# A change to a kernel

A Trainium2 kernel in Tile for eight cores. Each change is traced through the code before it is run; then its result is given, and at the end why.

## The inputs

From the reference program:

~~~python
kernel_name = 'mk_decoder_postln_d1_seqx_r8_91e4fd'
~~~

The reference program's inputs, by name, type and shape, before any split over the cores:

~~~text
x: bfloat16 [64, 64, 256]
ctx_2048: bfloat16 [64, 64, 256]
L0_attn_W_Q: bfloat16 [16, 256, 16]
L0_attn_W_K: bfloat16 [16, 256, 16]
L0_attn_W_V: bfloat16 [16, 256, 16]
L0_attn_W_G: bfloat16 [256, 256]
L0_attn_W_O: bfloat16 [256, 256]
L0_attn_gn_weight: bfloat16 [256]
L0_attn_gn_bias: bfloat16 [256]
L0_xattn_Wq: bfloat16 [256, 256]
L0_xattn_Wk: bfloat16 [64, 256]
L0_xattn_Wv: bfloat16 [64, 256]
L0_xattn_Wfc: bfloat16 [256, 256]
L0_xattn_bfc: bfloat16 [256]
L0_ffn_w1: bfloat16 [1024, 256]
L0_ffn_b1: bfloat16 [1024]
L0_ffn_w2: bfloat16 [256, 1024]
L0_ffn_b2: bfloat16 [256]
~~~

## The kernel

This version passes the check below.

~~~python
from contextlib import ExitStack
import ml_dtypes
import numpy as np
from concourse import bass, mybir
from concourse.libnrt import PhysicalAddress
from concourse.replica_groups import get_dma_mask_from_physical, logical_to_physical_core_id
BF = mybir.dt.bfloat16
FP = mybir.dt.float32
ALU = mybir.AluOpType
ACT = mybir.ActivationFunctionType
AX = mybir.AxisListType
ET = mybir.EngineType
SHIFT = 20.0
CORES = ("core_a", "core_b", "hbm")
def input_shard_spec():
    return {
        "x": (CORES, None, None),
        "ctx_2048": (CORES, None, None),
        "L0_ffn_w1": (CORES, None),
        "L0_ffn_w2": (None, CORES),
    }
def _tables():
    S, d, nh = 64, 16, 16
    half = d // 2
    f = np.float64
    xscale = (np.arange(0, d, 2, dtype=f) + 0.4 * d) / (1.4 * d)
    pos = np.arange(S, dtype=f)
    scale = xscale[None, :] ** (pos[:, None] / 64)
    inv = 1.0 / 10000.0 ** (np.arange(half, dtype=f) / half)
    sinu = pos[:, None] * inv[None, :]
    sin, cos = np.sin(sinu), np.cos(sinu)
    gam = 1.0 - np.exp(np.linspace(np.log(1.0 / 32), np.log(1.0 / 64), nh))
    sgn = np.where(np.arange(d) % 2 == 0, -1.0, 1.0)
    dup = lambda t: np.repeat(t, 2, axis=-1)
    out = np.zeros((128, 4, 2, S))
    for c in range(2):
        for nl in range(8):
            n = c * 8 + nl
            rows = slice(nl * 16, nl * 16 + 16)
            gq = (gam[n] ** pos)[:, None]
            gk = (gam[n] ** (-pos))[:, None]
            out[rows, 0, c] = (dup(cos * scale) * gq).T
            out[rows, 1, c] = (dup(sin * scale) * gq * sgn).T
            out[rows, 2, c] = (dup(cos / scale) * gk).T
            out[rows, 3, c] = (dup(sin / scale) * gk * sgn).T
    return out.reshape(128, 512)
def _consts():
    p = np.arange(128)
    ident = np.eye(128)
    blk = (p[:, None] // 16 == p[None, :] // 16) / 16.0
    causal = (np.arange(64)[None, :] >= (p % 64)[:, None]).astype(float)
    par = (p[:, None] // 16) % 2 == np.arange(2)[None, :]
    quad = (p[:, None] // 8) % 4 == np.arange(4)[None, :]
    pad = np.zeros((128, 2))
    cen = (np.eye(256) - 1.0 / 256).reshape(128, 512)
    return np.concatenate([ident, blk, causal, par, quad, pad, _tables(), cen], axis=1).astype(ml_dtypes.bfloat16)
C_HEAD = 328
C_TAB = 840
C_END = 1352
ORDER = """
msk_::0:0 xt0::0:0 xte0:A:0:0 rl0::0:0 xt1::1:0 rr1:G:0:0 xte1:D:0:0 xpkc0::2:0 rr0:A:0:0 xmkc0::0:0 rl1::0:0
xpks0::3:0 xpkc1::0:0 g0::1:0 ga0::0:0 xmks0::0:0 g1::2:0 ga1::0:0 kka0:G:0:0 xpqs0::3:0 xpqc0::1:0 tbl::0:0
kzm0:G:0:0 kv::2:0 xmkc1::0:0 wvp::0:0 xpks1::0:0 kve:A:0:0 xmqs0::0:0 xpqs1::3:0 xmqc0::0:0 ct1::1:0 s_00::0:0
wvs::0:0 wfr:A:0:0 xmks1::0:0 vt::2:0 s_01::1:0 xmqs1::0:0 vte::0:0 m00::0:0 ct0::0:0 v0::3:0 cte1:A:0:0
xpqc1::2:0 kvd:G:0:0 kka1:G:0:0 cte0:A:0:0 ve0:A:0:0 v1::1:0 ve1:A:0:0 kxp0::0:0 m01::0:0 kzm1:G:0:0 y0::3:0
ysq0::0:0 xmqc1::0:0 s_11::0:0 kxp1::2:0 wop::0:0 kxe0:A:0:0 s_10::1:0 gn0::1:0 m11::0:0 wos1:G:0:0 kxe1:A:0:0
vxp::0:0 gnl0::0:0 oa0::2:0 m10::0:0 y1::1:0 yga0::0:0 gya0::0:0 wos0:G:0:0 vb_::3:0 vbe::0:0 vxe:A:0:0
ysq1::0:0 ob0::0:0 gn1::0:0 ab_::0:0 oa1::3:0 yga1::0:0 lsq01::0:0 lv01::1:0 gnl1::0:0 gya1::0:0 wxp::0:0
ll01::0:0 wxe:D:0:0 ob1::0:0 wfp::1:0 lsq11::0:0 kzp0::0:0 lx01::0:0 xq0::0:0 cc1::0:0 kzp1::0:0 x1ba0::0:0
lv11::2:0 xqe0:D:0:0 t1::0:0 ll11::0:0 xs11::0:0 t2::0:0 wfe:D:0:0 lx11::0:0 t3::0:0 xe_11::0:0 xs01::1:0
t40::0:0 xe_01::0:0 t41::0:0 xq1::2:0 xs00::0:0 xe_00::0:0 x1ba1::0:0 xs10::1:0 xqe1:D:0:0 xe_10::0:0 t5::1:0
xs21::0:0 xe_21::0:0 xv0::3:0 xs20::1:0 t6:D:0:0 xr0::0:0 xv1::0:0 xe_20::0:0 xr1::0:0 fa0::0:0 xs31::0:0
xo0::2:0 xs30::1:0 fb0::1:0 xoe0:D:0:0 xe_31::0:0 xv2::3:0 fc0::0:0 xe_30::0:0 cc2::0:0 xf0::0:0 exo::0:0
xv3::2:0 xr2::0:0 cond0::1:0 lsq02::0:0 lv02::1:0 xr3::0:0 xo1::3:0 fa1::0:0 ll02::0:0 xoe1:D:0:0 fb1::2:0
fc1::0:0 lx02::0:0 xf1::1:0 cond1::3:0 lsq12::0:0 lv12::3:0 ll12::0:0 tbg::0:0 fu02::2:0 fu00::0:0 lx12::0:0
fg00::0:0 fu01::3:0 fg01::0:0 fg02::0:0 fu10::1:0 fu03::0:0 fd00::0:0 fd01::0:0 fd02::0:0 fg03::0:0 x2ba0::0:0
x2ba1::0:0 fg10::0:0 fd03::0:0 ba01::0:0 fu11::3:0 fg11::0:0 fu12::2:0 fu13::0:0 ba00::0:0 fd10::1:0 bp_01::0:0
bn01::0:0 bp_00::0:0 bn00::0:0 ex0::0:0 fg12::0:0 fe10::1:0 fe11::0:0 fg13::0:0 fd11::0:0 fe12::0:0 fe13::0:0
fd12::0:0 tbl3::0:0 ba11::0:0 fd13::0:0 bl1::0:0 ba10::0:0 bn11::0:0 bl0::0:0 bn10::0:0 ex1::0:0
"""
def kernel(tc, ins, outs):
    nc = tc.nc
    V, A, G, PE = nc.vector, nc.scalar, nc.gpsimd, nc.tensor
    groups = [list(range(8))]
    cdram = nc.inline_tensor(_consts(), name="ktab")
    out = outs[0]
    with (
        tc.sbuf_pool(name="sb", bufs=1) as sb,
        tc.psum_pool(name="psc", bufs=1) as psc,
        tc.psum_pool(name="pmm", bufs=1) as pmm,
        tc.manual_schedule(engines={ET.PE, ET.Activation, ET.DVE, ET.Pool, ET.SP}),
    ):
        cur = ["", 0, 0]
        def mm(shape, dt=FP):
            t = pmm.tile(shape, dt, name="mmt", tag=f"mm{cur[1]}")
            if cur[2]:
                flat = t[:].rearrange("p a b -> p (a b)") if len(shape) == 3 else t[:]
                for _ in range(cur[2]):
                    PE.matmul(flat, wz[:, 0:128], wz[:], start=True, stop=True)
            return t
        def sc():
            t = psc.tile([128, 2, 512], FP, name="sct", tag=f"sc{cur[1]}")
            for _ in range(cur[2]):
                PE.matmul(t[:, 0, :], wz[:, 0:128], wz[:], start=True, stop=True)
            return t
        def T(name, shape, dt=BF):
            return sb.tile(shape, dt, name=name)
        def rows2(key):
            return ins[key][:, :].rearrange("(c p) e -> p c e", p=128)
        def heads_src(name):
            return ins["L0_attn_" + name][:, :, :].rearrange("n (p c) d -> p n (c d)", c=2)
        xn = T("xn", [128, 4, 256])
        con = T("con", [128, C_END])
        w1n = T("w1n", [128, 256])
        w2n = T("w2n", [128, 2, 128])
        wk = T("wk", [128, 16, 2, 16])
        wq = T("wq", [128, 16, 2, 16])
        wv = T("wv", [128, 16, 2, 16])
        wg = T("wg", [128, 2, 256])
        cn = T("cn", [128, 4, 256])
        wkv = T("wkv", [128, 256])
        wo = T("wo", [128, 2, 256])
        wxq = T("wxq", [128, 2, 256])
        wfc = T("wfc", [128, 2, 256])
        vrow = T("vrow", [16, 128])
        xsrc = ins["x"][:, :, :].rearrange("b s h -> (b s) h").rearrange("(t p) h -> p t h", p=128)
        flat = "p n c d -> p n (c d)"
        nc.sync.dma_start(out=xn[:, 0:2, :], in_=xsrc[:, 0:2, :])
        nc.scalar.dma_start(out=con[:, 0:C_HEAD], in_=cdram[:, 0:C_HEAD])
        nc.sync.dma_start(out=xn[:, 2:4, :], in_=xsrc[:, 2:4, :])
        A.preload_act_table_set("silu_and_others")
        nc.scalar.dma_start(out=wk[:].rearrange(flat), in_=heads_src("W_K"))
        G.dma_start(out=w1n[:], in_=ins["L0_ffn_w1"][:, :])
        nc.sync.dma_start(out=con[:, C_HEAD:C_TAB], in_=cdram[:, C_HEAD:C_TAB])
        nc.sync.dma_start(out=wq[:].rearrange(flat), in_=heads_src("W_Q"))
        G.dma_start(out=w2n[:], in_=rows2("L0_ffn_w2"))
        nc.sync.dma_start(out=wg[:], in_=ins["L0_attn_W_G"][:, :].rearrange("(p c) e -> p c e", c=2))
        nc.sync.dma_start(out=wv[:].rearrange(flat), in_=heads_src("W_V"))
        nc.sync.dma_start(out=cn[:], in_=ins["ctx_2048"][:, :, :].rearrange("b s h -> (b s) h").rearrange("(t p) h -> p t h", p=128))
        nc.sync.dma_start(out=wkv[0:64, :], in_=ins["L0_xattn_Wk"][:, :])
        nc.sync.dma_start(out=wkv[64:128, :], in_=ins["L0_xattn_Wv"][:, :])
        nc.sync.dma_start(out=con[:, C_TAB:C_END], in_=cdram[:, C_TAB:C_END])
        nc.sync.dma_start(out=wo[:], in_=rows2("L0_attn_W_O"))
        nc.sync.dma_start(out=wxq[:], in_=rows2("L0_xattn_Wq"))
        nc.sync.dma_start(out=wfc[:], in_=ins["L0_xattn_Wfc"][:, :].rearrange("(p c) e -> p c e", c=2))
        for key, lo, n in (("L0_ffn_b1", 0, 8), ("L0_attn_gn_weight", 8, 2), ("L0_attn_gn_bias", 10, 2), ("L0_xattn_bfc", 12, 2), ("L0_ffn_b2", 14, 2)):
            G.dma_start(out=vrow[lo:lo + n, :], in_=ins[key][:].rearrange("(c p) -> c p", p=128))
        ident = con[:, 0:128]
        blk = con[:, 128:256]
        causal = con[:, 256:320]
        tab = con[:, C_HEAD:C_TAB].rearrange("p (k c s) -> p k c s", k=4, c=2)
        cen = con[:, C_TAB:C_END].rearrange("p (c e) -> p c e", c=2)
        wz = T("wz", [128, 512])
        V.memset(wz[:], 0.0)
        ones = T("ones", [128, 128])
        V.memset(ones[:], 1.0 / 256)
        onec = T("onec", [128, 1])
        V.memset(onec[:], 1.0)
        onef = T("onef", [128, 128], FP)
        V.memset(onef[:], 1.0)
        onerow = T("onerow", [1, 128])
        V.memset(onerow[:], 1.0)
        eps = T("eps", [128, 1], FP)
        V.memset(eps[:], 1e-5)
        shf = T("shf", [128, 1], FP)
        V.memset(shf[:], -SHIFT)
        mhalf = T("mhalf", [128, 1], FP)
        V.memset(mhalf[:], -0.5)
        onesb = T("onesb", [128, 128])
        V.memset(onesb[:], 1.0)
        vb = T("vb", [128, 8, 8, 32])
        V.memset(vb[:], 0.0)
        vx = T("vx", [128, 8, 8, 2, 9])
        V.memset(vx[:], 0.0)
        for j in range(2):
            V.memset(vx[64 * j:64 * j + 64, :, :, j, 8:9], 1.0)
        wps = mm([128, 512])
        for _ in range(6):
            PE.matmul(wps[:], wz[:, 0:128], wz[:], start=True, stop=True)
        msk = T("msk", [128, 6], FP)
        par, quad = msk[:, 0:2], msk[:, 2:6]
        ab = T("ab", [128, 2], FP)
        aball = T("aball", [128, 8, 2], FP)
        xT = T("xT", [128, 2, 512])
        cT = T("cT", [128, 2, 512])
        kz = T("kz", [128, 2, 8, 2, 64])
        qc = T("qc", [128, 2, 512])
        qs = T("qs", [128, 2, 512])
        kc = T("kc", [128, 2, 512])
        ks = T("ks", [128, 2, 512])
        kk = T("kk", [128, 2, 512])
        gate = T("gate", [128, 2, 512])
        ret = T("ret", [128, 2, 4, 8, 64])
        gy = T("gy", [128, 2, 512])
        yg = T("yg", [128, 2, 512])
        x1T = T("x1T", [128, 2, 512])
        x1b = T("x1b", [128, 2, 512])
        x2T = T("x2T", [128, 2, 512])
        sq = T("sq", [128, 3, 2, 512])
        rs = T("rs", [128, 3, 2, 512], FP)
        rb = T("rb", [128, 3, 2, 512])
        wvc = T("wvc", [128, 2, 256])
        wow = T("wow", [128, 2, 256])
        wob = T("wob", [128, 2, 256])
        wkvT = T("wkvT", [128, 2, 128])
        wkd = T("wkd", [128, 2, 8, 4, 8])
        wxqT = T("wxqT", [128, 2, 256])
        wfcT = T("wfcT", [128, 2, 256])
        kx = T("kx", [128, 2, 512])
        kzx = T("kzx", [128, 2, 8, 4, 64])
        vecf = T("vecf", [128, 16], FP)
        bfcc = T("bfcc", [128, 2], FP)
        def HS(hf):
            return slice(hf * 256, hf * 256 + 256)
        P = {}
        atoms = {}
        def at(fn, *args):
            atoms[fn.__name__ + "".join(str(a) for a in args)] = lambda: fn(*args)
        def cp(dst, src):
            (V.tensor_copy if cur[0] == "D" else A.copy)(dst, src)
        def proj(w, src, hf):
            ps = mm([128, 2, 256])
            for co in range(2):
                for c in range(2):
                    PE.matmul(ps[:, co, :], w[:, c, co * 128:(co + 1) * 128], src[:, c, HS(hf)], start=(c == 0), stop=(c == 1))
            return ps
        def transp4(src, hf, strided):
            ps = mm([128, 2, 256], BF)
            for tt in range(2):
                s = src[:, 2 * hf + tt, :]
                s = s.rearrange("p (m c) -> p c m", c=2) if strided else s.rearrange("p (c m) -> p c m", c=2)
                for c in range(2):
                    PE.transpose(ps[:, c, tt * 128:(tt + 1) * 128], s[:, c, :], ident)
            return ps
        def msk_():
            V.tensor_copy(msk[:], con[:, 320:326])
        def xt(hf):
            P["xt", hf] = transp4(xn, hf, True)
        def xte(hf):
            cp(xT[:, :, HS(hf)], P["xt", hf][:])
        wkk, wkr, wqq, wqr = (T(n, [128, 2, 256]) for n in ("wkk", "wkr", "wqq", "wqr"))
        def rl(k):
            t, w = ((wkk, wk), (wqq, wq))[k]
            V.tensor_copy(t[:].rearrange("p c (n d) -> p n c d", d=16), w[:])
        def rr(k):
            t, w = ((wkr, wk), (wqr, wq))[k]
            for c in range(2):
                (G.tensor_copy if cur[0] == "G" else A.copy)(
                    t[:, c, :].rearrange("p (n m two) -> p n m two", m=8, two=2),
                    w[:, :, c, :].rearrange("p n (m two) -> p n m two", two=2)[:, :, :, ::-1],
                )
        XP = {"kc": (kc, wkk, 2), "ks": (ks, wkr, 3), "qc": (qc, wqq, 0), "qs": (qs, wqr, 1)}
        def xp(k, hf):
            P[k, hf] = proj(XP[k][1], xT, hf)
        def tabm(k, dst, src, hf):
            V.tensor_tensor(
                dst.rearrange("p c (b s) -> p c b s", s=64),
                src.rearrange("p c (b s) -> p c b s", s=64),
                tab[:, k, :, :].unsqueeze(2).broadcast_to([128, 2, 4, 64]),
                ALU.mult,
            )
        def xm(k, hf):
            tabm(XP[k][2], XP[k][0][:, :, HS(hf)], P[k, hf][:], hf)
        xev = T("xev", [128, 4, 2, 256])
        def xe(k, hf):
            A.copy(xev[:, XP[k][2], :, :], P[k, hf][:])
        def xm2(k, hf):
            tabm(XP[k][2], XP[k][0][:, :, HS(hf)], xev[:, XP[k][2], :, :], hf)
        def kka(hf):
            (G if cur[0] == "G" else V).tensor_tensor(kk[:, :, HS(hf)], kc[:, :, HS(hf)], ks[:, :, HS(hf)], ALU.add)
        def kzm(hf):
            for v in range(2):
                args = (kz[:, :, hf * 4:hf * 4 + 4, v, :], kk[:, :, HS(hf)].rearrange("p c (b s) -> p c b s", s=64), par[:, v:v + 1])
                if cur[0] == "G":
                    G.tensor_scalar(*args, 1.0, ALU.mult, ALU.mult)
                else:
                    V.tensor_scalar(*args, None, ALU.mult)
        def g(hf):
            P["g", hf] = proj(wg, xT, hf)
        def ga(hf):
            A.activation(gate[:, :, HS(hf)], P["g", hf][:], ACT.Silu)
        def tbl():
            P["tab"] = "e"
            A.preload_act_table_set("natural_log_exp_and_others")
        def wvp():
            vm = T("vm", [128, 32], FP)
            V.tensor_reduce(out=vm[:], in_=wv[:].rearrange("p n c d -> p (n c) d"), axis=AX.X, op=ALU.add)
            vm2 = T("vm2", [128, 16, 2])
            V.tensor_scalar(vm2[:].rearrange("p n c -> p (n c)"), vm[:], 1.0 / 16, None, ALU.mult)
            P["vm2"] = vm2
        def wvs():
            G.tensor_tensor(
                wvc[:].rearrange("p c (n d) -> p n c d", d=16), wv[:],
                P["vm2"][:].unsqueeze(3).broadcast_to([128, 16, 2, 16]), ALU.subtract)
        def v(hf):
            pV = mm([128, 4, 128])
            P["v", hf] = pV
            for b in range(4):
                for c in range(2):
                    for u in range(2):
                        PE.matmul(
                            pV[64 * u:64 * u + 64, b, :],
                            xT[:, c, hf * 256 + b * 64:hf * 256 + b * 64 + 64],
                            wvc[:, c, :].rearrange("p (q two d) -> p q two d", two=2, d=16)[:, :, u, :],
                            start=(c == 0), stop=(c == 1),
                        )
        def ve(hf):
            pV = P["v", hf]
            for u in range(2):
                cp(vb[64 * u:64 * u + 64, hf * 4:hf * 4 + 4, :, 16 * u:16 * u + 16], pV[64 * u:64 * u + 64, :, :].rearrange("p b (q d) -> p b q d", d=16))
        def s_(hf, rp):
            ps = sc()
            P["s", hf, rp] = ps
            for b in range(4):
                for c in range(2):
                    tok = slice(hf * 256 + b * 64, hf * 256 + b * 64 + 64)
                    for i, q in enumerate((qc, qs)):
                        for r in (2 * rp, 2 * rp + 1):
                            rows = slice(32 * r, 32 * r + 32)
                            o = ps[:, r % 2, (b * 2 + c) * 64:(b * 2 + c) * 64 + 64]
                            lw = kz[rows, c, hf * 4 + b, :, :].rearrange("p a k -> p (a k)")
                            PE.matmul(o, lw, q[rows, c, tok], start=(i == 0), stop=(i == 1), tile_position=(32 * r, 0))
        def m(hf, rp):
            V.tensor_tensor(
                ret[:, hf, 2 * rp:2 * rp + 2, :, :].rearrange("p r k s -> p (r k) s"),
                P["s", hf, rp][:].rearrange("p r (k s) -> p (r k) s", s=64),
                causal.unsqueeze(1).broadcast_to([128, 16, 64]),
                ALU.mult,
            )
        def y(hf):
            pY = mm([128, 2, 256])
            P["y", hf] = pY
            for rp in range(2):
                for c in range(2):
                    for b in range(4):
                        for r in (2 * rp, 2 * rp + 1):
                            PE.matmul(pY[32 * r:32 * r + 32, c, b * 64:b * 64 + 64], vb[:, hf * 4 + b, c * 4 + r, :], ret[:, hf, r, b * 2 + c, :], start=True, stop=True, tile_position=(0, 32 * r))
        def ysq(hf):
            A.activation(sq[:, 0, :, HS(hf)], P["y", hf][:], ACT.Square)
        def yga(hf):
            V.tensor_tensor(yg[:, :, HS(hf)], P["y", hf][:], gate[:, :, HS(hf)], ALU.mult)
        def gn(hf):
            pv = mm([128, 2, 256])
            P["gn", hf] = pv
            for c in range(2):
                PE.matmul(pv[:, c, :], blk, sq[:, 0, c, HS(hf)], start=True, stop=True)
        def gnl(hf):
            hs = HS(hf)
            A.activation(rs[:, 0, :, hs], P["gn", hf][:], ACT.Ln, bias=eps[:])
            A.activation(rb[:, 0, :, hs], rs[:, 0, :, hs], ACT.Exp, scale=-0.5)
        def gya(hf):
            hs = HS(hf)
            V.tensor_tensor(gy[:, :, hs], yg[:, :, hs], rb[:, 0, :, hs], ALU.mult)
        vecb = T("vecb", [128, 16])
        def vt():
            pt = mm([128, 16], BF)
            P["vt"] = pt
            PE.transpose(pt[:], vrow[:], ident[0:16, 0:16])
        def vte():
            A.copy(vecb[:], P["vt"][:])
            A.copy(vecf[:], vecb[:])
        def vb_():
            pb = mm([128, 1])
            P["vb"] = pb
            for c in range(2):
                PE.matmul(pb[:], ones[:], vecb[:, 12 + c:13 + c], start=(c == 0), stop=(c == 1))
        def vbe():
            V.tensor_tensor(bfcc[:], vecf[:, 12:14], P["vb"][:].broadcast_to([128, 2]), ALU.subtract)
        def wop():
            om = T("om", [128, 2], FP)
            V.tensor_reduce(out=om[:], in_=wo[:], axis=AX.X, op=ALU.add)
            om2 = T("om2", [128, 2], FP)
            V.tensor_scalar(om2[:], om[:], 1.0 / 256, None, ALU.mult)
            P["om2"] = om2
            nb = T("nb", [128, 4], FP)
            P["nb"] = nb
            V.scalar_tensor_tensor(nb[:].rearrange("p (k c) -> p k c", k=2), om[:].unsqueeze(1).broadcast_to([128, 2, 2]), -1.0 / 256, vecf[:, 8:12].rearrange("p (k c) -> p k c", k=2), ALU.mult, ALU.mult)
        def wos(k):
            om2 = P["om2"]
            for c in range(2):
                t = (wow, wob)[k]
                j = 8 + 2 * k + c
                if cur[0] == "G":
                    G.tensor_scalar(t[:, c, :], wo[:, c, :], vecf[:, j:j + 1], P["nb"][:, 2 * k + c:2 * k + c + 1], ALU.mult, ALU.add)
                    continue
                V.tensor_scalar(t[:, c, :], wo[:, c, :], om2[:, c:c + 1], vecf[:, j:j + 1], ALU.subtract, ALU.mult)
        def oa(hf):
            pr = mm([128, 2, 256])
            P["pr", hf] = pr
            for co in range(2):
                cs = slice(co * 128, co * 128 + 128)
                for k, (w, src) in enumerate(((cen, xT), (wob, gate))):
                    for c in range(2):
                        PE.matmul(pr[:, co, :], w[:, c, cs], src[:, c, HS(hf)], start=(k == 0 and c == 0 and co == 0), stop=False)
        def ob(hf):
            pr = P["pr", hf]
            for co in range(2):
                for c in range(2):
                    PE.matmul(pr[:, co, :], wow[:, c, co * 128:co * 128 + 128], gy[:, c, HS(hf)], start=False, stop=(c == 1 and co == 1))
        def lsq(hf, slot):
            A.activation(sq[:, slot, :, HS(hf)], P["pr", hf][:], ACT.Square)
        def lv(hf, slot):
            pv = mm([128, 256])
            P["lv", hf] = pv
            for c in range(2):
                PE.matmul(pv[:], ones[:], sq[:, slot, c, HS(hf)], start=(c == 0), stop=(c == 1))
        def ll(hf, slot):
            hs = HS(hf)
            A.activation(rs[:, slot, 0, hs], P["lv", hf][:], ACT.Ln, bias=eps[:])
            A.activation(rb[:, slot, 0, hs], rs[:, slot, 0, hs], ACT.Exp, scale=-0.5)
        def lx(hf, slot):
            hs = HS(hf)
            dst = (None, x1T, x2T)[slot]
            V.tensor_tensor(dst[:, :, hs], P["pr", hf][:], rb[:, slot, 0:1, hs].broadcast_to([128, 2, 256]), ALU.mult)
        def x1ba(hf):
            for c in range(2):
                G.tensor_scalar(x1b[:, c, HS(hf)], x1T[:, c, HS(hf)], 1.0, bfcc[:, c:c + 1], ALU.mult, ALU.add)
        ve2 = T("ve2", [128, 2, 2], FP)
        rd2 = T("rd2", [128, 2, 2], FP)
        diag = T("diag", [128, 2, 2, 128])
        def tv(hf):
            pv = mm([128, 2])
            P["tv", hf] = pv
            for t in range(2):
                for c in range(2):
                    tok = slice(hf * 256 + t * 128, hf * 256 + t * 128 + 128)
                    PE.matmul(pv[:, t:t + 1], sq[:, 2, c, tok], ones[:, 0:1], start=(c == 0), stop=(c == 1))
        def tve(hf):
            V.tensor_scalar(ve2[:, hf, :], P["tv", hf][:], 1e-5, None, ALU.add)
        def tpw(hf):
            G.tensor_tensor(rd2[:, hf, :], ve2[:, hf, :], mhalf[:].broadcast_to([128, 2]), ALU.pow)
        def tdg(hf):
            for t in range(2):
                V.tensor_scalar(diag[:, hf, t, :], ident, rd2[:, hf, t:t + 1], None, ALU.mult)
        def tb(hf):
            pb = mm([128, 1, 256])
            P["tb", hf] = pb
            PE.matmul(pb[:, 0, :], onesb[:], diag[:, hf, :, :].rearrange("p t k -> p (t k)"), start=True, stop=True)
        def tbe(hf):
            cp(rb[:, 2, 0, HS(hf)], P["tb", hf][:, 0, :])
        def ct(hf):
            P["ct", hf] = transp4(cn, hf, False)
        def cte(hf):
            cp(cT[:, :, HS(hf)], P["ct", hf][:])
        def kv():
            ps = mm([128, 2, 128], BF)
            P["kv"] = ps
            for c in range(2):
                PE.transpose(ps[:, c, :], wkv[:, c * 128:(c + 1) * 128], ident)
        def kve():
            cp(wkvT[:], P["kv"][:])
        def kvd():
            for c in range(2):
                (G.tensor_copy if cur[0] == "G" else A.copy)(wkd[:, c, :, :, :], wkvT[:, c, 0:64].rearrange("p (g d) -> p g d", d=8).unsqueeze(2).broadcast_to([128, 8, 4, 8]))
        def kxp(c):
            ps = mm([128, 512])
            P["kx", c] = ps
            for ci in range(2):
                PE.matmul(ps[:], wkd[:, ci, 4 * c:4 * c + 4, :, :].rearrange("p g j d -> p (g j d)"), cT[:, ci, :], start=(ci == 0), stop=(ci == 1))
        def kxe(c):
            cp(kx[:, c, :], P["kx", c][:])
        def kzp(c):
            for j in range(4):
                G.tensor_scalar(kzx[:, c, :, j, :], kx[:, c, :].rearrange("p (b s) -> p b s", s=64), quad[:, j:j + 1], 1.0, ALU.mult, ALU.mult)
        def vxp():
            ps = mm([128, 8, 64])
            P["vx"] = ps
            for b in range(8):
                for ci in range(2):
                    for j in range(2):
                        PE.matmul(ps[64 * j:64 * j + 64, b, :], cT[:, ci, b * 64:b * 64 + 64], wkvT[:, ci, 64:128], start=(ci == 0), stop=(ci == 1))
        def vxe():
            for j in range(2):
                rows = slice(64 * j, 64 * j + 64)
                cp(vx[rows, :, :, j, 0:8], P["vx"][rows, :, :].rearrange("p b (g d) -> p b g d", d=8))
        def wxp():
            ps = mm([128, 2, 256], BF)
            P["wx"] = ps
            for ci in range(2):
                for co in range(2):
                    PE.transpose(ps[:, ci, co * 128:(co + 1) * 128], wxq[:, co, ci * 128:(ci + 1) * 128], ident)
        def wxe():
            cp(wxqT[:], P["wx"][:])
        wfr_t = T("wfr_t", [128, 2, 256])
        def wfr():
            for e in range(2):
                (G.tensor_copy if cur[0] == "G" else cp)(
                    wfr_t[:, e, :].rearrange("q (p g k) -> q p g k", p=2, k=16),
                    wfc[:, e, :].rearrange("q (g p k) -> q p g k", p=2, k=16),
                )
        def wfp():
            ps = mm([128, 2, 256])
            P["wf"] = ps
            for ci in range(2):
                for e in range(2):
                    PE.matmul(ps[:, ci, :], wfr_t[:, e, ci * 128:(ci + 1) * 128], cen[:, e, :], start=(e == 0), stop=(e == 1))
        def wfe():
            cp(wfcT[:], P["wf"][:])
        wall = T("wall", [128, 8, 512])
        wmine = T("wmine", [128, 512])
        absum = T("absum", [128, 2], FP)
        thr = T("thr", [128, 2], FP)
        nthr = T("nthr", [128, 2], FP)
        wneg = T("wneg", [128, 512])
        wter = T("wter", [128, 512])
        def ab_():
            V.tensor_reduce(out=ab[:, 0:1], in_=w1n[:], axis=AX.X, op=ALU.add, apply_absolute_value=True)
            V.tensor_reduce(out=ab[:, 1:2], in_=w2n[:], axis=AX.XY, op=ALU.add, apply_absolute_value=True)
        def cc1():
            with tc.collective(replica_groups=groups, shared_outs=[aball[:]], sems=1) as cc:
                inc = cc.remote_dma_broadcast_einops(aball[:], ab[:], remote_sem=cc.sems[0], repeat="R p f -> S p R f")
                cc.wait_inc(cc.sems[0], inc, acquire=[aball[:]])
        def t1():
            V.tensor_reduce(out=absum[:], in_=aball[:].rearrange("p r k -> p k r"), axis=AX.X, op=ALU.add)
        def t2():
            P["t2"] = mm([128, 2])
            PE.matmul(P["t2"][:], onef[:], absum[:], start=True, stop=True)
        def t3():
            V.tensor_scalar(thr[:], P["t2"][:], 2.0 ** -18, 0.7, ALU.mult, ALU.mult)
            V.tensor_scalar(nthr[:], thr[:], -1.0, None, ALU.mult)
        def t4(i):
            src = (w1n[:], w2n[:].rearrange("p c f -> p (c f)"))[i]
            sl = slice(256 * i, 256 * i + 256)
            V.tensor_scalar(wneg[:, sl], src, nthr[:, i:i + 1], None, ALU.is_le)
            V.scalar_tensor_tensor(wter[:, sl], src, thr[:, i:i + 1], wneg[:, sl], ALU.is_ge, ALU.subtract)
        def t5():
            pw = mm([128, 512], BF)
            P["t5"] = pw
            for i in range(4):
                PE.transpose(pw[:, i * 128:(i + 1) * 128], wter[:, i * 128:(i + 1) * 128], ident)
        def t6():
            cp(wmine[:], P["t5"][:])
        def cc2():
            with tc.collective(replica_groups=groups, shared_outs=[wall[:]], sems=1) as cc:
                inc = cc.remote_dma_broadcast_einops(wall[:], wmine[:], remote_sem=cc.sems[0], repeat="R p f -> S p R f")
                cc.wait_inc(cc.sems[0], inc, acquire=[wall[:]])
        qT = T("qT", [128, 2, 512])
        pex = T("pex", [128, 4, 4, 512])
        osb = T("osb", [128, 4, 256])
        rec = T("rec", [128, 4, 32], FP)
        oT = T("oT", [128, 2, 512])
        def xq(hf):
            P["xq", hf] = proj(wxqT, x1T, hf)
        def xqe(hf):
            cp(qT[:, :, HS(hf)], P["xq", hf][:])
        def xs(bpi, rp):
            ps = sc()
            P["xs", bpi, rp] = ps
            for b2 in range(2):
                b = bpi * 2 + b2
                for c in range(2):
                    for p in range(2):
                        idx = (b2 * 2 + c) * 2 + p
                        for r in (2 * rp, 2 * rp + 1):
                            rows = slice(32 * r, 32 * r + 32)
                            PE.matmul(
                                ps[:, r % 2, idx * 64:idx * 64 + 64],
                                kzx[rows, c, b, 2 * p:2 * p + 2, :].rearrange("p a k -> p (a k)"),
                                qT[rows, c, b * 64:b * 64 + 64],
                                start=True, stop=True, tile_position=(32 * r, 0),
                            )
        def xe_(bpi, rp):
            A.activation(pex[:, bpi, 2 * rp:2 * rp + 2, :], P["xs", bpi, rp][:], ACT.Exp, bias=shf[:], scale=8.0 ** -0.5)
        def xv(bpi):
            po = mm([128, 2, 8, 2, 9])
            P["xv", bpi] = po
            for rp in range(2):
                for gg in (2 * rp, 2 * rp + 1, 2 * rp + 4, 2 * rp + 5):
                    c, r = gg // 4, gg % 4
                    for b2 in range(2):
                        k = (b2 * 2 + c) * 128
                        PE.matmul(
                            po[:, b2, gg, :, :].rearrange("p a d -> p (a d)"),
                            pex[:, bpi, r, k:k + 128],
                            vx[:, bpi * 2 + b2, gg, :, :].rearrange("p a d -> p (a d)"),
                            start=True, stop=True,
                        )
        def xr(bpi):
            xrm(bpi, P["xv", bpi][:])
        def xrm(bpi, po):
            po3 = po.rearrange("p b g a d -> p (b g a) d")
            V.reciprocal(rec[:, bpi, :].unsqueeze(2), po3[:, :, 8:9])
            V.tensor_tensor(osb[:, bpi, :].rearrange("p (h d) -> p h d", d=8), po3[:, :, 0:8], rec[:, bpi, :].unsqueeze(2).broadcast_to([128, 32, 8]), ALU.mult)
        g1 = T("g1", [128, 2, 64])
        g2 = T("g2", [128, 2, 64])
        flag = T("flag", [1, 2], mybir.dt.int32)
        def fa(hf):
            r2 = rec[:, 2 * hf:2 * hf + 2, :].rearrange("p b h -> p (b h)")
            V.tensor_scalar(g1[:, hf, :], r2, 1e-33, None, ALU.is_ge)
            V.scalar_tensor_tensor(g2[:, hf, :], r2, 1e30, g1[:, hf, :], ALU.is_le, ALU.mult)
        def fb(hf):
            P["fb", hf] = mm([1, 64])
            PE.matmul(P["fb", hf][:], onec[:], g2[:, hf, :], start=True, stop=True)
        def fc(hf):
            V.tensor_reduce(out=flag[:, hf:hf + 1], in_=P["fb", hf][:], axis=AX.X, op=ALU.min)
        att = T("att", [64, 4, 512])
        dif = T("dif", [64, 512], FP)
        mx = T("mx", [64, 8], FP)
        qb = T("qb", [128, 2, 64])
        kb = T("kb", [128, 2, 256])
        vb1 = T("vb1", [128, 8, 18])
        pxb = T("pxb", [128, 4, 256])
        recb = T("recb", [64, 32], FP)
        osbb = T("osbb", [64, 8, 256])
        def cond(hf):
            rv = nc.values_load(flag[:, hf:hf + 1], min_val=0, max_val=256)
            with tc.If(rv < 128, preferred_fallthrough_block=False):
                if P["tab"] != "e":
                    A.preload_act_table_set("natural_log_exp_and_others")
                bs = mm([128, 512])
                with tc.For_i(4 * hf, 4 * hf + 4) as b:
                    V.tensor_copy(qb[:], qT[:, :, bass.ds(b * 64, 64)])
                    V.tensor_copy(kb[:].rearrange("p c (o j k) -> p c o j k", o=1, k=64), kzx[:, :, bass.ds(b, 1), :, :])
                    V.tensor_copy(vb1[:].rearrange("p g (o a d) -> p o g a d", o=1, a=2), vx[:, bass.ds(b, 1), :, :, :])
                    for r in range(4):
                        rows = slice(32 * r, 32 * r + 32)
                        for c in range(2):
                            PE.matmul(bs[0:64, c * 256:c * 256 + 256], qb[rows, c, :], kb[rows, c, :], start=True, stop=True, tile_position=(32 * r, 0))
                        sv = bs[0:64, :].rearrange("p (m k) -> p m k", k=64)
                        V.tensor_reduce(out=mx[:], in_=sv, axis=AX.X, op=ALU.max)
                        V.tensor_tensor(dif[:].rearrange("p (m k) -> p m k", k=64), sv, mx[:].unsqueeze(2).broadcast_to([64, 8, 64]), ALU.subtract)
                        A.activation(att[:, r, :], dif[:], ACT.Exp, scale=8.0 ** -0.5)
                    for r in range(4):
                        for m4 in range(4):
                            PE.matmul(bs[:, m4 * 64:m4 * 64 + 64], att[:, r, m4 * 128:m4 * 128 + 128], ident[0:64, 0:64], start=True, stop=True)
                        V.tensor_copy(pxb[:, r, :], bs[:, 0:256])
                    po = bs[0:64, 0:288].rearrange("p (g a d) -> p g a d", g=8, a=2)
                    for gg in range(8):
                        for p in range(2):
                            k = (gg // 4 * 2 + p) * 64
                            PE.matmul(po[:, gg, p, :], pxb[:, gg % 4, k:k + 64], vb1[:, gg, :], start=True, stop=True)
                    po3 = po.rearrange("p g q (h d) -> p (g q h) d", d=9)
                    V.reciprocal(recb[:].unsqueeze(2), po3[:, :, 8:9])
                    V.tensor_tensor(osbb[:, bass.ds(b, 1), :].rearrange("p o (h d) -> p (o h) d", d=8), po3[:, :, 0:8], recb[:].unsqueeze(2).broadcast_to([64, 32, 8]), ALU.mult)
                for p in range(2):
                    V.tensor_copy(
                        osb[64 * p:64 * p + 64, 2 * hf:2 * hf + 2, :].rearrange("q t (b g k) -> q (t b) g k", b=2, k=16),
                        osbb[:, 4 * hf:4 * hf + 4, :].rearrange("q b (g p k) -> q b p g k", p=2, k=16)[:, :, p, :, :],
                    )
                bo = bs[:].rearrange("p (c t) -> p c t", c=2)
                for t in range(4):
                    PE.matmul(bo[:, :, t * 64:t * 64 + 64], osb[:, hf * 2 + t // 2, (t % 2) * 128:(t % 2) * 128 + 128], ident, start=True, stop=True)
                V.tensor_copy(oT[:, :, HS(hf)], bo)
                xfm(hf, P["pr", hf][:])
                if P["tab"] != "e":
                    A.preload_act_table_set("gelu_and_others")
        def xo(hf):
            pt = mm([128, 2, 256], BF)
            P["xo", hf] = pt
            for bp in range(2):
                for b2 in range(2):
                    t0 = bp * 128 + b2 * 64
                    PE.transpose(pt[:, :, t0:t0 + 64], osb[:, hf * 2 + bp, b2 * 128:(b2 + 1) * 128], ident)
        def xoe(hf):
            cp(oT[:, :, HS(hf)], P["xo", hf][:])
        def xf(hf):
            hs = HS(hf)
            pr = mm([128, 2, 256])
            P["pr", hf] = pr
            xfm(hf, pr[:])
        def xfm(hf, pr):
            hs = HS(hf)
            for co in range(2):
                cs = slice(co * 128, co * 128 + 128)
                PE.matmul(pr[:, co, :], ident, x1b[:, co, hs], start=True, stop=False)
                for c in range(2):
                    PE.matmul(pr[:, co, :], wfcT[:, c, cs], oT[:, c, hs], start=False, stop=(c == 1))
        hT = T("hT", [128, 8, 512])
        every = [T("every0", [128, 8, 512]), T("every1", [128, 8, 256]), T("every2", [128, 8, 256])]
        def tbg():
            P["tab"] = "g"
            A.preload_act_table_set("gelu_and_others")
        def fu(hf, q):
            ps = mm([128, 2, 256])
            P["fu", hf, q] = ps
            for i in range(2):
                for c in range(2):
                    PE.matmul(ps[:, i, :], wall[:, 2 * q + i, c * 128:(c + 1) * 128], x2T[:, c, HS(hf)], start=(c == 0), stop=(c == 1))
        def fg(hf, q):
            for i in range(2):
                f = 2 * q + i
                A.activation(hT[:, f, HS(hf)], P["fu", hf, q][:, i, :], ACT.Gelu, bias=vecf[:, f:f + 1])
        def tsel(t, hf, i):
            return t[:, HS(hf)].rearrange("p (t two) -> p t two", two=2)[:, :, i]
        x2b = T("x2b", [128, 2, 512])
        def x2ba(hf):
            for c in range(2):
                G.tensor_scalar(x2b[:, c, HS(hf)], x2T[:, c, HS(hf)], 1.0, vecf[:, 14 + c:15 + c], ALU.mult, ALU.add)
        def fdm(hf, i, f):
            o = P["pf", hf, i]
            if f == 7:
                for c in range(2):
                    PE.matmul(o[:, c * 128:(c + 1) * 128], tsel(x2b[:, c, :], hf, i), ident, start=False, stop=False)
            PE.matmul(o, tsel(hT[:, f, :], hf, i), wall[:, f, 256:512], start=(f == 0), stop=(f == 7))
        def fd(hf, q):
            if q == 0:
                t = sc()
                for i in range(2 - hf):
                    P["pf", hf, i] = t[:, i, 0:256]
            for f in (2 * q, 2 * q + 1):
                for i in range(2 - hf):
                    fdm(hf, i, f)
        def fe(hf, q):
            if q == 0:
                P["pf", hf, 1] = mm([128, 512])[:, 0:256]
            for f in (2 * q, 2 * q + 1):
                fdm(hf, 1, f)
        mine = T("mine", [128, 2, 2, 256])
        st = T("st", [128, 2, 2, 6], FP)
        mv = T("mv", [128, 2, 2, 2], FP)
        ve3 = T("ve3", [128, 2, 2], FP)
        rd3 = T("rd3", [128, 2, 2], FP)
        def ba(hf, i):
            V.bn_stats(st[:, hf, i, :], P["pf", hf, i])
            V.bn_aggr(mv[:, hf, i, :], st[:, hf, i, :])
            if hf == 0:
                V.tensor_scalar(ve3[:, hf, i:i + 1], mv[:, hf, i, 1:2], 1e-5, None, ALU.add)
        rl3 = T("rl3", [128, 2], FP)
        def tbl3():
            A.preload_act_table_set("natural_log_exp_and_others")
        def bl(i):
            A.activation(rl3[:, i:i + 1], mv[:, 1, i, 1:2], ACT.Ln, bias=eps[:])
            A.activation(rd3[:, 1, i:i + 1], rl3[:, i:i + 1], ACT.Exp, scale=-0.5)
        def bp_(hf, i):
            G.tensor_tensor(rd3[:, hf, i:i + 1], ve3[:, hf, i:i + 1], mhalf[:], ALU.pow)
        def bn(hf, i):
            V.tensor_scalar(mine[:, hf, i, :], P["pf", hf, i], mv[:, hf, i, 0:1], rd3[:, hf, i:i + 1], ALU.subtract, ALU.mult)
        outv = out[:, :, :].rearrange("b s d -> (b s) d").rearrange("(r h p i) d -> h p r (i d)", r=8, h=2, p=128)
        stack = ExitStack()
        def exo():
            P["cc"] = stack.enter_context(tc.collective(replica_groups=groups, shared_outs=[e[:] for e in every], sems=3))
        def ex(hf):
            cc = P["cc"]
            pieces = ((0, slice(0, 512)),) if hf == 0 else ((1, slice(0, 256)), (2, slice(256, 512)))
            for arm in tc.SwitchCoreId([ET.Pool, ET.SP], n=128):
                rank = arm.logical % 8
                phys = [logical_to_physical_core_id(arm.logical - rank + r, arm.node_id_4) for r in range(8)]
                target = PhysicalAddress.from_phys(phys[0], node_id=arm.node_id_4)
                for sem, cols in pieces:
                    cc.remote_dma(
                        every[sem][:, rank, :],
                        mine[:, hf, :, :].rearrange("p i d -> p (i d)")[:, cols],
                        remote_sem=cc.sems[sem],
                        pid=target.pnc,
                        routing_id=target.rid,
                        dma_engine_mask=get_dma_mask_from_physical(arm.pa.phys, phys[0]),
                    )
                if rank == 0:
                    inc = sum(bin(get_dma_mask_from_physical(p, phys[0])).count("1") for p in phys)
                    for sem, cols in pieces:
                        cc.wait_inc(cc.sems[sem], inc, acquire=[every[sem][:]])
                        nc.sync.dma_start(out=outv[hf][:, :, cols], in_=every[sem][:])
            if hf:
                stack.close()
        for fn in (msk_, tbl, wvp, vt, vte, vb_, vbe, wop, wvs, kv, kve, kvd, vxp, vxe, wxp, wxe, wfr, wfp, wfe, ab_, cc1, t1, t2, t3, t5, t6, cc2, exo, tbg, tbl3):
            at(fn)
        for i in range(2):
            at(bl, i)
        for hf in range(2):
            for fn in (xt, xte, rl, rr, kka, kzm, g, ga, v, ve, y, ysq, yga, gn, gnl, gya, oa, ob, x1ba, tv, tve, tpw, tdg, tb, tbe, ct, cte, kxp, kxe, kzp, t4, xq, xqe, fa, fb, fc, cond, xo, xoe, xf, x2ba, ex, wos):
                at(fn, hf)
            for k in XP:
                for fn in (xp, xm, xe, xm2):
                    at(fn, k, hf)
            for k in range(2):
                for fn in (s_, m, ba, bp_, bn):
                    at(fn, hf, k)
            for k in (1, 2):
                for fn in (lsq, lv, ll, lx):
                    at(fn, hf, k)
            for q in range(4):
                for fn in (fu, fg, fd, fe):
                    at(fn, hf, q)
        for bpi in range(4):
            for fn in (xv, xr):
                at(fn, bpi)
            for rp in range(2):
                at(xs, bpi, rp)
                at(xe_, bpi, rp)
        for item in ORDER.split():
            name, eng, slot, warm = item.split(":")
            cur[:] = eng, int(slot), int(warm)
            atoms[name]()
~~~

## The check

Each version is built for the chip and then run in the instruction-level simulator with its race detector on. The run must end, and the outputs must be finite and agree with the reference within bounds. A version can fail by a data race, a semaphore race, a deadlock, NaN or inf, wrong values, a read of memory that it has not written, or a refusal by the build. The simulator fills memory that was never written with NaN and refuses most reads of bytes that still belong to an earlier tile. Tile gives a tile its slot at its first write; tiles of one tag take their slots in the order in which the code first writes them, while other ready work may be reordered; a deadlock over slots is found when the kernel is built. The race detector takes semaphore waits and drains, with what follows from them, as order. Queue order serves between TensorE's matmuls and transposes, except in the row-tile case below; on another engine it does not order a compute instruction's write after an earlier compute instruction's read, whatever the distance. It also counts as data races, when nothing orders them, two engines on one PSUM bank and 32-partition quadrant, reads included; two matmuls from different row tiles of one tiling mode into one bank and quadrant; and two Pool instructions in which different Q7 cores both read or both write the same 16 partitions, the cores being counted from each operand's start partition. A wait on an engine's compute instruction covers its earlier compute instructions. Most reads of SBUF or PSUM bytes last written under another tensor's name are refused, padding included.

## Change 1, to the kernel above

~~~diff
--- before.py
+++ after.py
@@ -58,25 +58,25 @@
 C_TAB = 840
 C_END = 1352
 ORDER = """
-msk_::0:0 xt0::0:0 xte0:A:0:0 rl0::0:0 xt1::1:0 rr1:G:0:0 xte1:D:0:0 xpkc0::2:0 rr0:A:0:0 xmkc0::0:0 rl1::0:0
-xpks0::3:0 xpkc1::0:0 g0::1:0 ga0::0:0 xmks0::0:0 g1::2:0 ga1::0:0 kka0:G:0:0 xpqs0::3:0 xpqc0::1:0 tbl::0:0
-kzm0:G:0:0 kv::2:0 xmkc1::0:0 wvp::0:0 xpks1::0:0 kve:A:0:0 xmqs0::0:0 xpqs1::3:0 xmqc0::0:0 ct1::1:0 s_00::0:0
-wvs::0:0 wfr:A:0:0 xmks1::0:0 vt::2:0 s_01::1:0 xmqs1::0:0 vte::0:0 m00::0:0 ct0::0:0 v0::3:0 cte1:A:0:0
-xpqc1::2:0 kvd:G:0:0 kka1:G:0:0 cte0:A:0:0 ve0:A:0:0 v1::1:0 ve1:A:0:0 kxp0::0:0 m01::0:0 kzm1:G:0:0 y0::3:0
-ysq0::0:0 xmqc1::0:0 s_11::0:0 kxp1::2:0 wop::0:0 kxe0:A:0:0 s_10::1:0 gn0::1:0 m11::0:0 wos1:G:0:0 kxe1:A:0:0
-vxp::0:0 gnl0::0:0 oa0::2:0 m10::0:0 y1::1:0 yga0::0:0 gya0::0:0 wos0:G:0:0 vb_::3:0 vbe::0:0 vxe:A:0:0
-ysq1::0:0 ob0::0:0 gn1::0:0 ab_::0:0 oa1::3:0 yga1::0:0 lsq01::0:0 lv01::1:0 gnl1::0:0 gya1::0:0 wxp::0:0
-ll01::0:0 wxe:D:0:0 ob1::0:0 wfp::1:0 lsq11::0:0 kzp0::0:0 lx01::0:0 xq0::0:0 cc1::0:0 kzp1::0:0 x1ba0::0:0
-lv11::2:0 xqe0:D:0:0 t1::0:0 ll11::0:0 xs11::0:0 t2::0:0 wfe:D:0:0 lx11::0:0 t3::0:0 xe_11::0:0 xs01::1:0
-t40::0:0 xe_01::0:0 t41::0:0 xq1::2:0 xs00::0:0 xe_00::0:0 x1ba1::0:0 xs10::1:0 xqe1:D:0:0 xe_10::0:0 t5::1:0
-xs21::0:0 xe_21::0:0 xv0::3:0 xs20::1:0 t6:D:0:0 xr0::0:0 xv1::0:0 xe_20::0:0 xr1::0:0 fa0::0:0 xs31::0:0
-xo0::2:0 xs30::1:0 fb0::1:0 xoe0:D:0:0 xe_31::0:0 xv2::3:0 fc0::0:0 xe_30::0:0 cc2::0:0 xf0::0:0 exo::0:0
-xv3::2:0 xr2::0:0 cond0::1:0 lsq02::0:0 lv02::1:0 xr3::0:0 xo1::3:0 fa1::0:0 ll02::0:0 xoe1:D:0:0 fb1::2:0
-fc1::0:0 lx02::0:0 xf1::1:0 cond1::3:0 lsq12::0:0 lv12::3:0 ll12::0:0 tbg::0:0 fu02::2:0 fu00::0:0 lx12::0:0
-fg00::0:0 fu01::3:0 fg01::0:0 fg02::0:0 fu10::1:0 fu03::0:0 fd00::0:0 fd01::0:0 fd02::0:0 fg03::0:0 x2ba0::0:0
-x2ba1::0:0 fg10::0:0 fd03::0:0 ba01::0:0 fu11::3:0 fg11::0:0 fu12::2:0 fu13::0:0 ba00::0:0 fd10::1:0 bp_01::0:0
-bn01::0:0 bp_00::0:0 bn00::0:0 ex0::0:0 fg12::0:0 fe10::1:0 fe11::0:0 fg13::0:0 fd11::0:0 fe12::0:0 fe13::0:0
-fd12::0:0 tbl3::0:0 ba11::0:0 fd13::0:0 bl1::0:0 ba10::0:0 bn11::0:0 bl0::0:0 bn10::0:0 ex1::0:0
+xt1::0:0 rl0::0:0 xte1:A:0:0 xt0::1:0 rr0:G:0:0 xte0:D:0:0 msk_::0:0 xpkc1::2:0 ab_::0:0 xmkc1::0:0 xpkc0::3:0
+xpks1::0:0 rl1::0:0 xmks1::0:0 rr1:A:0:0 g1::1:0 ga1::0:0 cc1::0:0 g0::2:0 xpqc1::0:0 xmkc0::0:0 kv::1:0
+wvp::0:0 ct0::3:0 xmqc1::0:0 kka1:G:0:0 ga0::0:0 kve:A:0:0 xpqs1::2:0 kzm1:G:0:0 xmqs1::0:0 xpks0::1:0
+xmks0::0:0 cte0:A:0:0 vt::3:0 xpqs0::0:0 wvs::0:0 kvd:A:0:0 s_10::0:0 s_11::1:0 xmqs0::0:0 kka0:G:0:0 wxp::2:0
+vte::0:0 kzm0:G:0:0 m11::0:0 tbl::0:0 wxe:A:0:0 ct1::3:0 cte1:A:0:0 v1::1:0 m10::0:0 xpqc0::0:0 xmqc0::0:0
+v0::2:0 kxp1::3:0 t1::0:0 wfr:G:0:0 ve1:A:0:0 ve0:A:0:0 y1::1:0 ysq1::0:0 kxe1:A:0:0 s_00::1:0 wop::0:0
+s_01::0:0 m01::0:0 kxp0::0:0 wos1:G:0:0 kxe0:A:0:0 wos0:G:0:0 gn1::2:0 kzp0::0:0 m00::0:0 yga1::0:0 t2::3:0
+oa1::0:0 gnl1::0:0 y0::2:0 vb_::1:0 gya1::0:0 t3::0:0 vbe::0:0 yga0::0:0 ysq0::0:0 ob1::0:0 gn0::3:0 oa0::1:0
+lsq11::0:0 lv11::2:0 t40::0:0 t41::0:0 gnl0::0:0 gya0::0:0 t5::3:0 ll11::0:0 t6:D:0:0 kzp1::0:0 ob0::0:0
+lx11::0:0 wfp::2:0 xq1::3:0 lsq01::0:0 cc2::0:0 lv01::0:0 wfe:A:0:0 xqe1:D:0:0 ll01::0:0 vxp::2:0 xs31::0:0
+xe_31::0:0 xs30::1:0 xe_30::0:0 xs21::0:0 xe_21::0:0 lx01::0:0 xq0::3:0 xs20::1:0 vxe:D:0:0 xqe0:D:0:0
+xe_20::0:0 xv3::0:0 xs11::0:0 xs10::1:0 xe_11::0:0 xv2::1:0 xr3::0:0 xs00::0:0 xe_10::0:0 xr2::0:0 xo1::2:0
+xs01::1:0 x1ba1::0:0 fa1::0:0 exo::0:0 xoe1:D:0:0 xv1::3:0 xe_00::0:0 fb1::0:0 fc1::0:0 xf1::1:0 xe_01::0:0
+x1ba0::0:0 xv0::2:0 xr1::0:0 cond1::0:0 lsq12::0:0 lv12::0:0 xr0::0:0 xo0::3:0 fa0::0:0 xoe0:D:0:0 fb0::2:0
+ll12::0:0 fc0::0:0 lx12::0:0 x2ba1::0:0 xf0::0:0 cond0::3:0 lsq02::0:0 lv02::3:0 ll02::0:0 fu10::2:0 lx02::0:0
+fu00::1:0 tbg::0:0 fg00::0:0 fu01::3:0 fu03::0:0 fg01::0:0 fu02::1:0 fg02::0:0 x2ba0::0:0 fd00::0:0 fd01::0:0
+fd02::0:0 fg03::0:0 fd03::0:0 ba00::0:0 ba01::0:0 bp_00::0:0 fg10::0:0 fu11::3:0 bn00::0:0 fg11::0:0 fu12::1:0
+fu13::0:0 fd10::1:0 bp_01::0:0 fd11::0:0 fe10::2:0 fg12::0:0 fg13::0:0 fd12::0:0 fd13::0:0 fe11::0:0 fe12::0:0
+bn01::0:0 tbl3::0:0 fe13::0:0 ex0::0:0 ba10::0:0 bl0::0:0 ba11::0:0 bl1::0:0 bn10::0:0 bn11::0:0 ex1::0:0
 """
 def kernel(tc, ins, outs):
     nc = tc.nc
@@ -309,15 +309,16 @@
             for u in range(2):
                 cp(vb[64 * u:64 * u + 64, hf * 4:hf * 4 + 4, :, 16 * u:16 * u + 16], pV[64 * u:64 * u + 64, :, :].rearrange("p b (q d) -> p b q d", d=16))
         def s_(hf, rp):
-            ps = sc()
-            P["s", hf, rp] = ps
+            P["s", hf, rp] = sc()
+            if not rp:
+                return
             for b in range(4):
                 for c in range(2):
                     tok = slice(hf * 256 + b * 64, hf * 256 + b * 64 + 64)
                     for i, q in enumerate((qc, qs)):
-                        for r in (2 * rp, 2 * rp + 1):
+                        for r in range(4):
                             rows = slice(32 * r, 32 * r + 32)
-                            o = ps[:, r % 2, (b * 2 + c) * 64:(b * 2 + c) * 64 + 64]
+                            o = P["s", hf, r // 2][:, r % 2, (b * 2 + c) * 64:(b * 2 + c) * 64 + 64]
                             lw = kz[rows, c, hf * 4 + b, :, :].rearrange("p a k -> p (a k)")
                             PE.matmul(o, lw, q[rows, c, tok], start=(i == 0), stop=(i == 1), tile_position=(32 * r, 0))
         def m(hf, rp):
@@ -543,38 +544,40 @@
             P["xq", hf] = proj(wxqT, x1T, hf)
         def xqe(hf):
             cp(qT[:, :, HS(hf)], P["xq", hf][:])
-        def xs(bpi, rp):
+        def xs(bpi, b2):
             ps = sc()
-            P["xs", bpi, rp] = ps
-            for b2 in range(2):
-                b = bpi * 2 + b2
-                for c in range(2):
-                    for p in range(2):
-                        idx = (b2 * 2 + c) * 2 + p
-                        for r in (2 * rp, 2 * rp + 1):
-                            rows = slice(32 * r, 32 * r + 32)
-                            PE.matmul(
-                                ps[:, r % 2, idx * 64:idx * 64 + 64],
-                                kzx[rows, c, b, 2 * p:2 * p + 2, :].rearrange("p a k -> p (a k)"),
-                                qT[rows, c, b * 64:b * 64 + 64],
-                                start=True, stop=True, tile_position=(32 * r, 0),
-                            )
-        def xe_(bpi, rp):
-            A.activation(pex[:, bpi, 2 * rp:2 * rp + 2, :], P["xs", bpi, rp][:], ACT.Exp, bias=shf[:], scale=8.0 ** -0.5)
+            P["xs", bpi, b2] = ps
+            b = bpi * 2 + b2
+            for c in range(2):
+                for p in range(2):
+                    for r in (0, 2, 1, 3):
+                        rows = slice(32 * r, 32 * r + 32)
+                        k = ((r % 2) * 4 + c * 2 + p) * 64
+                        PE.matmul(
+                            ps[:, r // 2, k:k + 64],
+                            kzx[rows, c, b, 2 * p:2 * p + 2, :].rearrange("p a k -> p (a k)"),
+                            qT[rows, c, b * 64:b * 64 + 64],
+                            start=True, stop=True, tile_position=(32 * r, 0),
+                        )
+        def xe_(bpi, b2):
+            A.activation(
+                pex[:, bpi, :, b2 * 256:b2 * 256 + 256],
+                P["xs", bpi, b2][:].rearrange("p t (r k) -> p (t r) k", r=2),
+                ACT.Exp, bias=shf[:], scale=8.0 ** -0.5,
+            )
         def xv(bpi):
             po = mm([128, 2, 8, 2, 9])
             P["xv", bpi] = po
-            for rp in range(2):
-                for gg in (2 * rp, 2 * rp + 1, 2 * rp + 4, 2 * rp + 5):
+            for b2 in range(2):
+                for gg in range(8):
                     c, r = gg // 4, gg % 4
-                    for b2 in range(2):
-                        k = (b2 * 2 + c) * 128
-                        PE.matmul(
-                            po[:, b2, gg, :, :].rearrange("p a d -> p (a d)"),
-                            pex[:, bpi, r, k:k + 128],
-                            vx[:, bpi * 2 + b2, gg, :, :].rearrange("p a d -> p (a d)"),
-                            start=True, stop=True,
-                        )
+                    k = (b2 * 2 + c) * 128
+                    PE.matmul(
+                        po[:, b2, gg, :, :].rearrange("p a d -> p (a d)"),
+                        pex[:, bpi, r, k:k + 128],
+                        vx[:, bpi * 2 + b2, gg, :, :].rearrange("p a d -> p (a d)"),
+                        start=True, stop=True,
+                    )
         def xr(bpi):
             xrm(bpi, P["xv", bpi][:])
         def xrm(bpi, po):
@@ -688,7 +691,7 @@
                 G.tensor_scalar(x2b[:, c, HS(hf)], x2T[:, c, HS(hf)], 1.0, vecf[:, 14 + c:15 + c], ALU.mult, ALU.add)
         def fdm(hf, i, f):
             o = P["pf", hf, i]
-            if f == 7:
+            if f == 1:
                 for c in range(2):
                     PE.matmul(o[:, c * 128:(c + 1) * 128], tsel(x2b[:, c, :], hf, i), ident, start=False, stop=False)
             PE.matmul(o, tsel(hT[:, f, :], hf, i), wall[:, f, 256:512], start=(f == 0), stop=(f == 7))
~~~

### Trace

1. The hunks in order.
- ORDER is rewritten. It touches every atom's position, engine letter and pool slot (`mm0`-`mm3`, `sc0`, `sc1`).
- `s_(hf, rp)`: both `sc` tiles are taken. The rp=1 call issues the matmuls of all four row groups, into `P["s", hf, r // 2][:, r % 2, ...]`.
- `xs(bpi, b2)`: the second index is now the batch, and the output is `ps[:, r // 2, k:k + 64]` with r in (0, 2, 1, 3).
- `xe_(bpi, b2)`: one Exp reads the two-bank tile and writes `pex[:, bpi, :, b2*256:b2*256+256]`.
- `xv`: loop order changes, b2 outermost.
- `fdm`: the `x2b` residual matmuls move from f == 7 to f == 1.

2. ORDER, slots of `mm`. Does any tag get a new tile before the old one's readers are in the order?
- mm0: wps, xt1 (xte1), xpks1 (xmks1), xpqc1 (xmqc1), xpqs0 (xmqs0), xpqc0 (xmqc0), kxp0 (kxe0), oa1 (lx11), lv01 (ll01), xv3 (xr3), fb1 (fc1), cond1, lv12 (ll12), xf0 (lx02), fu03 (fg03), fu13.
- mm1: xt0, g1 (ga1), kv (kve), xpks0 (xmks0), v1 (ve1), y1 (ysq1, yga1), vb_ (vbe), oa0 (lx01), xv2 (xr2), xf1 (lx12), fu00 (fg00), fu02 (fg02), fu12.
- mm2: xpkc1, g0 (ga0), xpqs1 (xmqs1), wxp (wxe), v0 (ve0), gn1 (gnl1), y0, lv11 (ll11), wfp (wfe), vxp (vxe), xo1 (xoe1), xv0 (xr0), fb0 (fc0), fu10 (fg10), fe10.
- mm3: xpkc0, ct0, vt, ct1, kxp1, t2, gn0, t5, xq1, xq0, xv1, xo0, cond0, lv02, fu01, fu11.

In each case the last reader stands before the next tile's first writer; for example `gnl0` is before `t5`, and `xr1` is before `xo0`. No slot cycle is found here.

3. ORDER, `sc`. The sequence is s_10/s_11 on 0/1, then s_00 on 1 and s_01 on 0. `s_00` only calls `sc()` and returns, with warm 0, so its first write comes inside `s_01`. The former holders are read by `m11` and `m10`, both earlier. Later, xs31/xs30, xs21/xs20, xs11/xs10 and xs00/xs01 alternate, each after the Exp that reads the former holder (xe_31 before xs21, xe_30 before xs20, xe_21 before xs11, xe_20 before xs10, xe_11 before xs00, xe_10 before xs01). fd00 takes sc0 after xe_00, and fd10 takes sc1 after xe_01. Closed.

4. ORDER, values written before use.
- `msk_` is before `kzm1`.
- `rl1` and `rr1` are before xpqc1 and xpqs1.
- `kvd` is before `kxp1`.
- `vte` is before `wop`, and `wop` before both `wos`.
- `vbe` is before `x1ba1`; `vxe` is before `xv3`; `x2ba0` is before `fd00`; `x2ba1` is before `fd10`.
- `ab_` and `cc1` move up, but `ab_` reads only `w1n` and `w2n`, loaded by DMA, and `t1` follows `cc1`.
- `tbl` follows both `ga`, `tbg` follows both `cond`, and all `fg` follow `tbg`.

No unwritten read arises.

5. `s_`. Do row tiles share a bank? The output is `P["s", hf, r // 2][:, r % 2, ...]`. Row 0 goes to tile 0 bank 0, row 1 to tile 0 bank 1, row 2 to tile 1 bank 0, row 3 to tile 1 bank 1. Each tile is [128, 2, 512] FP, so each `[:, i, :]` is 2 KiB, exactly one bank. First trip b=0, c=0: columns 0-63 in four different banks. Last trip b=3, c=1: columns 448-511, same four banks. Each bank sees one row tile only, and qc then qs accumulate in that same row tile. Closed by `r // 2` together with `r % 2`.

6. `xs`, now with a single `ps`. The lines are `k = ((r % 2) * 4 + c * 2 + p) * 64` and `ps[:, r // 2, k:k + 64]`, with `tile_position=(32 * r, 0)`. First trip xs(3, 1), c=0, p=0:
- r=0: row tile 0, bank 0, columns 0-63
- r=2: row tile 64, bank 1, columns 0-63
- r=1: row tile 32, bank 0, columns 256-319
- r=3: row tile 96, bank 1, columns 256-319

The stationary operand `kzx[rows, c, b, 2*p:2*p+2, :]` is 32 rows by 128 columns, so every output covers partitions 0-127, that is all four quadrants.

A middle trip, c=1, p=0: r=0 writes bank 0 columns 128-191 and r=1 writes bank 0 columns 384-447. The last trip, c=1, p=1: r=0 at 192-255, r=1 at 448-511, still bank 0.

7. Is anything ordering row tile 0 against row tile 32 on bank 0? Both come from TensorE; between them stands only the r=2 matmul, with no wait, and the next reader is the single Exp after all sixteen. The columns are disjoint, but the Trainium skill's PSUM page says that two TensorE writes from different row tiles of one tiling mode into one bank and quadrant raise the collision, at four or more fp32 columns per matmul; these have 64. The alternation (0, 2, 1, 3) separates the neighbours but makes no order. The former code used `ps[:, r % 2, ...]` with r in a pair, so each row tile had its own bank. This one remains open as a data race, on every `xs` call.

8. `xe_`. Does the readout match? `"p t (r k) -> p (t r) k"` with r=2 gives index t*2 + r%2 = r and 256 columns, c and p inside. It is written to `pex[:, bpi, r, b2*256 + (c*2+p)*64]`. `xv` reads `k = (b2*2+c)*128`, 128 columns, which is p = 0, 1. The layout is the former one, so values agree apart from the collision.

9. `xv`. Each matmul is start=True, stop=True on its own columns, 18 wide, with full 128-row contraction, so no row tiling. The po tile is 288 fp32 = 1152 bytes, one bank. Order of groups does not matter. Closed.

10. `fdm`. The f=0 matmul has start=True over the whole 256 columns, then f=1 first adds the two residual blocks with start=False onto columns whose bits are set, then f=1 to 7 add. `stop` stays at f == 7. `fe10` runs f=0, 1 for i=1 after `x2ba1`. The sum is unchanged.

11. Weighing. The build has no visible reason to refuse: shapes, slots and operand memories hold. The fault met in the run is step 7: row tiles 0 and 32 into bank 0, and 64 and 96 into bank 1, all four quadrants, on every trip of `xs`, independent of schedule. The forecast is a data race reported as a PSUM bank conflict between matmuls of different row tiles, first in `xs31`.

Verdict before the run: it fails with a data race (chance of passing: 4 in 100).

### Result

The version failed with a data race.

~~~text
concourse.bass_interp.WorkerRaceCondition: Worker process crashed during simulation: 1 (exit code 1), 2 (exit code 1), 4 (exit code 1), 5 (exit code 1), 7 (exit code 1), 8 (exit code 1)
Worker 1 raised bass_rust.PsumBankConflict: PSUM bank conflict (core 0): PE WRITE(sct_767) and the earlier PE WRITE(sct_767) both use PSUM bank 0, partitions 0-31, and nothing orders them: the earlier instruction is PE instruction #753 and engine PE is only synchronized with PE instructions through #683. PSUM collision: two Tensor Engine matmuls from different row tiles (stationary operands at SBUF partitions 0 and 32, tiling mode 32x128) write the same PSUM bank quadrant (partitions 0-127 and 0-127) without ordering. The PE array runs different row tiles of one tiling mode concurrently; on tr [cut]
Prior Instruction I-768 :  PE Matmult wait:S[DVE_88]>=51 out=[dt.float32@sct_767_set:[[1024, 128], [1, 64]]] in=[dt.bfloat16@qT_222_set+448:[[1024, 32], [1, 64]], dt.bfloat16@kzx_202_set+1792:[[4096, 32], [1, 128]]] start_tensor_calc=True stop_tensor_calc=True tile_size=(32, 128) tile_position=(0, 0) ldweights=False  layer=timed_kernel
Current Instruction I-770 :  PE Matmult out=[dt.float32@sct_767_set+256:[[1024, 128], [1, 64]]] in=[dt.bfloat16@qT_222_set+33216:[[1024, 32], [1, 64]], dt.bfloat16@kzx_202_set+132864:[[4096, 32], [1, 128]]] start_tensor_calc=True stop_tensor_calc=True tile_size=(32, 128) tile_position=(32, 0) ldweights=False  layer=timed_kernel
Prior Instruction Traceback:
File "kernel.py", line 786, in kernel
atoms[name]()
File "kernel.py", line 218, in <lambda>
atoms[fn.__name__ + "".join(str(a) for a in args)] = lambda: fn(*args)
File "kernel.py", line 556, in xs
PE.matmul(
~~~

## Trying a fix

Step 7 found this fault. The message's `sct_767` is the `ps` of `xs`; I-768 is r=0 at position (0, 0), and I-770 is r=1 at (32, 0) and element offset 256, both in bank 0. PE is synchronized only through #683, before #753. Two banks hold two row tiles: the tile must again carry one row pair over both batches.

~~~diff
--- before.py
+++ after.py
@@ -545,23 +545,24 @@
         def xqe(hf):
             cp(qT[:, :, HS(hf)], P["xq", hf][:])
-        def xs(bpi, b2):
+        def xs(bpi, rp):
             ps = sc()
-            P["xs", bpi, b2] = ps
-            b = bpi * 2 + b2
-            for c in range(2):
-                for p in range(2):
-                    for r in (0, 2, 1, 3):
-                        rows = slice(32 * r, 32 * r + 32)
-                        k = ((r % 2) * 4 + c * 2 + p) * 64
-                        PE.matmul(
-                            ps[:, r // 2, k:k + 64],
-                            kzx[rows, c, b, 2 * p:2 * p + 2, :].rearrange("p a k -> p (a k)"),
-                            qT[rows, c, b * 64:b * 64 + 64],
-                            start=True, stop=True, tile_position=(32 * r, 0),
-                        )
-        def xe_(bpi, b2):
+            P["xs", bpi, rp] = ps
+            for b2 in range(2):
+                b = bpi * 2 + b2
+                for c in range(2):
+                    for p in range(2):
+                        k = ((b2 * 2 + c) * 2 + p) * 64
+                        for r in (2 * rp, 2 * rp + 1):
+                            rows = slice(32 * r, 32 * r + 32)
+                            PE.matmul(
+                                ps[:, r % 2, k:k + 64],
+                                kzx[rows, c, b, 2 * p:2 * p + 2, :].rearrange("p a k -> p (a k)"),
+                                qT[rows, c, b * 64:b * 64 + 64],
+                                start=True, stop=True, tile_position=(32 * r, 0),
+                            )
+        def xe_(bpi, rp):
             A.activation(
-                pex[:, bpi, :, b2 * 256:b2 * 256 + 256],
-                P["xs", bpi, b2][:].rearrange("p t (r k) -> p (t r) k", r=2),
+                pex[:, bpi, 2 * rp:2 * rp + 2, :],
+                P["xs", bpi, rp][:],
                 ACT.Exp, bias=shf[:], scale=8.0 ** -0.5,
             )
~~~

Each `xs` call now has two row tiles, one per bank, and the next holder of the slot waits for the Exp. The new ORDER puts both Exps of a `bpi` before its `xv`, so the new batch-outer loop there still reads complete `pex`. Slots, `s_` and `fdm` stay as changed. `s_` already gives each row tile its own bank. The remaining risk is a later fault in the rewritten ORDER, after `xs31`, that this stop hid. Chance of passing: 87 in 100.

The patched version passed the check.

The run confirms that `xs` passes the check with the two row tiles of each pair in separate banks; it was not run on a chip. The patch cures the fault and gives up one part of the change, the per-batch tile and Exp. ORDER, `s_`, `fdm` and the new `xv` loop stay and pass together, none tested alone. The cause's "must again carry one row pair" is too strong: `s_` spreads four row tiles over the four banks of two `sc` tiles.

## Why change 1 failed

The deciding rule stands in the message and on the Trainium skill's PSUM page: different row tiles of one tiling mode may not write one bank and quadrant unordered, disjoint columns included. Before the change, `ps[:, r % 2, ...]` with `r in (2 * rp, 2 * rp + 1)` gave each row tile of a tile its own bank. A chip would be harmed: that page measures error 1004 at four or more fp32 columns, and these matmuls have 64.

The trace in hindsight. The forecast was right, for the right cause: step 7 decided it, with step 6's bank arithmetic.

Step 2's holder lists recount against the new ORDER, but its mm3 list names no readers, and `y0` on mm2 stands without its own. They are in time: for example `xmkc0` before `ct0`, `cte0` before `vt`, `vte` before `ct1`, and `yga0` and `ysq0` before `lv11`. Step 1 overstates the ORDER hunk: it does not change every atom's position, letter and slot, since `kka0:G` keeps its letter and `ex1` stays last.

The patched version keeps the new ORDER, `s_`, `fdm` and the batch-outer `xv`, which settles the slot, `s_`, `xv` and residual doubts for the simulator.

To carry over. When row-tiled matmuls are regrouped into a shared PSUM tile, list the bank and quadrants of each row tile: two row tiles of one tiling mode need different banks, different quadrants or real ordering, and disjoint columns or an interleaved issue order give neither.
